# A change to a kernel

A Trainium2 kernel in raw Bass. Each change is traced through the code before it is run; then its result is given, and at the end why.

## The inputs

From the reference program:

~~~python
kernel_name = 'mk_sandwich_d2_jaxref_r8_40e147'
~~~

The reference program's inputs, by name, type and shape:

~~~text
L0_attn_x: float32 [2, 1024, 128]
L0_attn_w: float32 [128]
L0_attn_u: float32 [128]
L0_attn_rk: float32 [128]
L0_attn_rv: float32 [128]
L0_attn_rr: float32 [128]
L0_attn_crk: float32 [128]
L0_attn_crr: float32 [128]
L0_attn_Wk: float32 [128, 128]
L0_attn_Wv: float32 [128, 128]
L0_attn_Wr: float32 [128, 128]
L0_attn_Wck: float32 [512, 128]
L0_attn_Wcv: float32 [128, 512]
L0_attn_Wcr: float32 [128, 128]
L0_attn_ln1_g: float32 [128]
L0_attn_ln1_b: float32 [128]
L0_attn_ln2_g: float32 [128]
L0_attn_ln2_b: float32 [128]
L0_ffn_wf: float32 [128, 128]
L0_ffn_uf: float32 [128, 128]
L0_ffn_bf: float32 [128]
L0_ffn_wi: float32 [128, 128]
L0_ffn_ui: float32 [128, 128]
L0_ffn_bi: float32 [128]
L0_ffn_wc: float32 [128, 128]
L0_ffn_uc: float32 [128, 128]
L0_ffn_bc: float32 [128]
L0_ffn_wo: float32 [128, 128]
L0_ffn_uo: float32 [128, 128]
L0_ffn_bo: float32 [128]
L0_ffn_in_c: float32 [128]
L1_attn_Wq: float32 [128, 128]
L1_attn_bq: float32 [128]
L1_attn_Wk: float32 [128, 128]
L1_attn_bk: float32 [128]
L1_attn_Wv: float32 [128, 128]
L1_attn_bv: float32 [128]
L1_attn_Wo: float32 [128, 128]
L1_attn_bo: float32 [128]
L1_ffn_w_router: float32 [8, 128]
L1_ffn_w_gate: float32 [8, 352, 128]
L1_ffn_w_up: float32 [8, 352, 128]
L1_ffn_w_down: float32 [8, 128, 352]
~~~

## The kernel

This version passes the check below. Parts that the changes do not touch are left out, as marked.

~~~python
from contextlib import ExitStack
import concourse.bass as bass
from concourse import mybir
ALU = mybir.AluOpType
ACT = mybir.ActivationFunctionType
AXX = mybir.AxisListType.X
F32 = mybir.dt.float32
BF16 = mybir.dt.bfloat16
I32 = mybir.dt.int32
U32 = mybir.dt.uint32
B, T, C = 2, 1024, 128
P = 128
NT = B * T // P
TB = T // P
CH = 512
NCH = B * T // CH
QPB = T // CH
TPC = CH // P
H, D = 16, 8
HG = 4
# ... lines 21 to 23 left out
NF = FIP // P
LN_EPS = 1e-5
# ... lines 26 to 36 stand in the diff
STK = D * NP6
NPT = 16
GROUPS = B * NG
ROUNDS = GROUPS * QPB
UNITS = TB * HG
NU = ROUNDS * UNITS
NSIDE = HG * TPC * QPB
# ... lines 44 to 50 left out
MROW = 96
def sandwich_kernel(nc, x_in, wt_in, vec_in, rows_in, cos_in, sin_in, wg_in, wu_in, wd_in, wrt_in, out):
    ctx = ExitStack()
    with ctx:
        def sb(name, shape, dt=F32):
            return ctx.enter_context(nc.sbuf_tensor(name, shape, dt))
        sems = {}
        def S(name):
            if name not in sems:
                sems[name] = ctx.enter_context(nc.semaphore(name))
            return sems[name]
        X = sb("X", [P, NT, C])
        XN = sb("XN", [P, NT, C])
        TM = sb("TM", [P, NT, C])
        CT = sb("CT", [P, B * T])
        XS = sb("XS", [P, B, T + 1])
# ... lines 67 to 75 stand in the diff
        WU = sb("WU", [P, E, FI])
        WD = sb("WD", [P, E, NF, C])
        WRT = sb("WRT", [P, E])
        ST = sb("ST", [P, NT, 6])
        MV = sb("MV", [P, NT, 2])
        RS = sb("RS", [P, NT])
        RS2 = sb("RS2", [P, NT])
# ... lines 83 to 91 left out
        bank = [ps01[0][:, :], ps01[1][:, :], PSP[0][:, 0:CH], PSP[0][:, CH:], PSP[1][:, 0:CH], PSP[1][:, CH:],
                ps67[0][:, :], ps67[1][:, :]]
        def blk(name):
            k = BLOCKS.index(name)
            return WT[:, k * P:(k + 1) * P]
# ... lines 97 to 105 stand in the diff
            return v
        Kc = [arena(0 + 4 * b, T) for b in range(B)]
        Vc = [arena(8 + 4 * b, T) for b in range(B)]
        SR = [arena(16 + 4 * b, T) for b in range(B)]
        DD = [arena(24 + 4 * b, T) for b in range(B)]
        EA = [arena(32 + 4 * b, T) for b in range(B)]
        EB = [arena(40 + 4 * b, T) for b in range(B)]
        MM = [arena(48 + 5 * b, T + 1) for b in range(B)]
        SS = [arena(58 + 5 * b, T + 1) for b in range(B)]
# ... lines 115 to 120 stand in the diff
        FG = [arena(0 + 2 * k, CH) for k in range(4)]
        IGT = [arena(8 + 2 * k, CH) for k in range(4)]
        GG = [arena(16 + 2 * k, CH) for k in range(4)]
        CST = [arena(24 + 4 * k, T) for k in range(2)]
        HH = arena(40, B * T).rearrange("p (i c) -> p i c", c=C)
        VS = ARENA[:, 0:32 * 256].rearrange("p (i h e) -> p i h e", h=H, e=32)
        PT = [arena(32 + 2 * k, CH) for k in range(NPT)]
        RT1 = [arena(32 + 2 * k, CH) for k in range(4)]
        RT2 = [arena(40 + 2 * k, CH) for k in range(4)]
        PARTS = [ARENA[:, (48 + 3 * k) * 256:(51 + 3 * k) * 256].bitcast(BF16).rearrange("p (s t) -> p s t", s=3)
                 for k in range(4)]
        QS = ARENA[:, 64 * 256:80 * 256].bitcast(BF16).rearrange("p (s q h t) -> p s q h t", s=2, q=QPB, h=HG)
        KS = ARENA[:, 80 * 256:96 * 256].bitcast(BF16).rearrange("p (s h t) -> p s h t", s=2, h=HG)
        OT = XN
        XSF = XS[:, :, :].rearrange("p b t -> p (b t)")
# ... lines 136 to 138 left out
        PO = XSF[:, 2 * CH:4 * CH].rearrange("p (i c) -> p i c", c=C)
# ... lines 140 to 147 left out
        QD = nc.dram_tensor("q_stacks", (P, NP6, B * T), BF16, kind="Internal").ap()
        KD = nc.dram_tensor("k_stacks", (P, NP6, B * T), BF16, kind="Internal").ap()
# ... lines 150 to 158 left out
        YK = [arena(52 + 8 * k, B * T // 2 * 2).rearrange("p (i c) -> p i c", c=C) for k in range(2)]
# ... lines 160 to 187 left out
        for rnd in range(ROUNDS):
# ... lines 189 to 204 left out
        class Steps:
            def __init__(self, eng, name):
                self.eng, self.sem, self.n = eng, S(name), 0
            def __call__(self, ins):
                ins.then_inc(self.sem, 1)
                self.n += 1
            def sync(self):
                self.eng.wait_ge(self.sem, self.n)
        @block.sync
        def _(sp):
            xv = x_in.rearrange("b (i p) c -> b p i c", p=P)
            n0 = BLOCKS.index("wf") * P
            sp.dma_start(X[:, 0:TB, :], xv[0]).then_inc(S("x_loaded0"), 16)
            sp.dma_start(VEC[:, :], vec_in).then_inc(S("vec_loaded"), 16)
            sp.dma_start(WT[:, 0:n0], wt_in[:, 0:n0]).then_inc(S("w1_loaded"), 16)
            sp.dma_start(X[:, TB:NT, :], xv[1]).then_inc(S("x_loaded1"), 16)
            sp.dma_start(WT[:, n0:], wt_in[:, n0:]).then_inc(S("w2_loaded"), 16)
            sp.dma_start(ROW[:, :], rows_in).then_inc(S("w2_loaded"), 16)
            sp.dma_start(COS[:, :], cos_in).then_inc(S("rope_loaded"), 16)
            sp.dma_start(SIN[:, :], sin_in).then_inc(S("rope_loaded"), 16)
            sp.dma_start(WG[:, :, :], wg_in).then_inc(S("moe_loaded"), 16)
            sp.dma_start(WU[:, :, :], wu_in).then_inc(S("moe_loaded"), 16)
            sp.dma_start(WD[:, :, :, :], wd_in).then_inc(S("moe_loaded"), 16)
            sp.dma_start(WRT[:, :], wrt_in).then_inc(S("moe_loaded"), 16)
            def load_stacks(g):
                b, h0, slot = g // NG, g % NG * HG, g % 2
                if g == 0:
                    sp.wait_ge(S("stacks_cleared"), 1)
                for k in range(4):
                    sp.wait_ge(S(f"parts_stored{k}"), 48 * (b + 1))
                v = KD.rearrange("(h d) s t -> h (d s) t", d=D)[h0:h0 + HG, :, b * T:(b + 1) * T]
                sp.dma_start(KS[0:STK, slot, :, :], v.rearrange("h r t -> r h t")).then_inc(S(f"stacks_loaded{slot}"), 16)
# ... lines 237 to 241 left out
            def place_maxima(rnd):
                sp.wait_ge(*side_used(("maxima", rnd)))
                dst = QS[MROW:MROW + 3, rnd // QPB % 2, rnd % QPB, :, :].rearrange("p h (t q) -> p (h t) q", q=P)
                sp.dma_start(dst, M3T[:, :]).then_inc(S("maxima_placed"), 16)
            for n in range(2 * NCH):
                c, side = n // 2, n % 2
                sp.wait_ge(S("parts_ready"), n + 1)
                ts = slice(c * CH, (c + 1) * CH)
                src, dst = PARTS[n % 4], (QD, KD)[side]
                at = 0
                for k in (3, 2, 1):
# ... lines 253 to 256 left out
                    sp.dma_start(dst[:, at:at + k, ts], s1).then_inc(S(f"parts_stored{n % 4}"), 16)
# ... lines 258 to 262 left out
            for g in range(GROUPS):
# ... lines 264 to 266 left out
                if g + 2 < GROUPS:
                    sp.wait_ge(S("scores_filled"), QPB * UNITS * (g + 1))
# ... lines 269 to 275 stand in the diff
            yd = YD[0:NPAIR, :].rearrange("(k i p) c -> k p i c", k=2, p=P)
            for b in range(B):
                ts = slice(b * TB, (b + 1) * TB)
                for k in range(2):
# ... lines 280 to 286 stand in the diff
        def _(pool):
            st = Steps(pool, "pool_steps")
            st(pool.memset(XS[:, :, 0:1], 0.0))
            for b in range(B):
                st(pool.memset(MM[b][:, 0:1], NEG))
                st(pool.memset(SS[b][:, 0:1], 1.0))
                last = pool.memset(AA[b][:, 0:1], 0.0)
                if b == B - 1:
# ... lines 295 to 314 stand in the diff
            pool.memset(KS[MROW:MROW + 3, :, :, :], 1.0).then_inc(S("stacks_cleared"), 1)
            pool.wait_ge(S("stacks_cleared"), 1)
            pool.wait_ge(S("h_filled"), NCH)
# ... lines 318 to 323 stand in the diff
                pool.tensor_tensor(t2, t1, parts[:, 0, :], ALU.subtract).then_inc(S("rest_ready"), 1)
                pool.wait_ge(S("part1_ready"), n + 1)
                pool.tensor_tensor(parts[:, 2, :], t2, parts[:, 1, :], ALU.subtract).then_inc(S("parts_ready"), 1)
            def split_maxima(rnd):
                pool.wait_ge(S("maxima_found"), rnd + 1)
                st(pool.tensor_scalar(MQ[:, :], MQ[:, :], -1.0, None, ALU.mult))
# ... lines 330 to 338 left out
                pool.tensor_tensor(M3[:, 2, :], MR[:, :], M3[:, 1, :], ALU.subtract).then_inc(S("maxima_ready"), 1)
            def place_output(rnd):
                pool.wait_ge(S("denominators_ready"), rnd + 1)
                b, h0, i0 = rnd // QPB // NG, rnd // QPB % NG * HG, (rnd // QPB // NG * QPB + rnd % QPB) * TPC
                dst = OT[:, i0:i0 + TPC, h0 * D:(h0 + HG) * D].rearrange("p t (j d) -> p t j d", d=D)
                pool.tensor_tensor(dst, OC[rnd % 2][:, :, :, 0:D],
                                   RDEN[:, rnd % 2, :, :].unsqueeze(3).to_broadcast([P, TPC, HG, D]), ALU.mult)\
                    .then_inc(S("output_placed"), 1)
# ... lines 347 to 354 stand in the diff
                if s < NS:
                    if s >= NX:
# ... lines 357 to 359 left out
                if s >= LAG:
                    t = s - LAG
# ... lines 362 to 367 stand in the diff
            def stats(tiles, src):
                for i in tiles:
                    st(dve.bn_stats(ST[:, i, :], src(i)))
                st.sync()
# ... lines 372 to 378 stand in the diff
                st.sync()
                st(dve.tensor_scalar(g, v.bitcast(I32), 1, None, ALU.logical_shift_right))
# ... lines 381 to 399 stand in the diff
            def tm(i):
# ... lines 401 to 422 stand in the diff
                stats(tiles, xt)
                rsqrt(RS, var_of(tiles), tiles)
                r1, r2 = RS[:, tiles[0]:tiles[-1] + 1], RS2[:, tiles[0]:tiles[-1] + 1]
                nd = ND[:, tiles[0]:tiles[-1] + 1]
                st(dve.tensor_tensor(nd, r1, r1, ALU.mult))
                st.sync()
# ... lines 429 to 441 stand in the diff
                st(dve.tensor_tensor(DD[b], MM[b][:, 0:T], Kc[b], ALU.subtract))
                st.sync()
                st(dve.tensor_scalar(EA[b], DD[b], 0.0, None, ALU.min))
                dve.tensor_scalar(EB[b], DD[b], 0.0, None, ALU.max).then_inc(S(f"d_ready{b}"), 1)
            for b in range(B):
                dve.wait_ge(S(f"ab_exp{b}"), 1)
                dve.tensor_tensor_scan(SS[b][:, 1:], EA[b], EB[b], 1.0, ALU.mult, ALU.add)\
                   .then_inc(S(f"s_ready{b}"), 1)
            for b in range(B):
                dve.wait_ge(S(f"log_s{b}"), 1)
                st(dve.tensor_tensor(DD[b], DD[b], Kc[b], ALU.add))
                st.sync()
                st(dve.tensor_scalar(EA[b], DD[b], 0.0, None, ALU.min))
# ... lines 455 to 461 stand in the diff
                st.sync()
                st(dve.tensor_tensor(EA[b], AA[b][:, 0:T], Vc[b], ALU.subtract))
            for b in range(B):
                dve.wait_ge(S(f"sig_z{b}"), 1)
                dve.wait_ge(S("kvr_evacuated"), 6 * b + 6)
                st.sync()
                st(dve.tensor_tensor(EA[b], EA[b], SG[b], ALU.mult))
                st.sync()
# ... lines 470 to 477 stand in the diff
                    v = XN[:, c * TPC:(c + 1) * TPC, :]
# ... lines 479 to 486 stand in the diff
                o = OUT1[:, c * TPC:(c + 1) * TPC, :]
                dve.tensor_tensor(o, SCR[c % 2].rearrange("p (i c) -> p i c", c=C),
                                  bank[4 + c % 2][:, :].rearrange("p (i c) -> p i c", c=C), ALU.mult)\
                   .then_inc(S("vc_used"), 1)
# ... lines 491 to 503 stand in the diff
                    st.sync()
                    add_ln(c // QPB - 1, lambda i: OUT1[:, i, :], f"l_in_ready{c // QPB - 1}")
            dve.wait_ge(S("uc0_ready"), 1)
            dve.tensor_tensor(GB0[:, 0:3], bank[7][:, 0:3], VEC[:, VECS.index("bf"):VECS.index("bf") + 3],
                              ALU.add).then_inc(S("gate_bias_ready"), 1)
            for t in range(B):
                for q in range(QPB):
# ... lines 511 to 514 left out
                    if t == 0:
                        st.sync()
                        dve.scalar_tensor_tensor(out=new, in0=FG[k], scalar=vec("in_c"), in1=IGT[k], op0=ALU.mult,
                                                 op1=ALU.add).then_inc(S("cell_ready"), 1)
                    else:
                        st(dve.tensor_tensor(FG[k], FG[k], CST[0][:, q * CH:(q + 1) * CH], ALU.mult))
                        st.sync()
                        dve.tensor_tensor(new, FG[k], IGT[k], ALU.add).then_inc(S("cell_ready"), 1)
# ... lines 523 to 526 left out
            for c in range(NCH):
                cs = slice(c % QPB * CH, (c % QPB + 1) * CH)
                for side in range(2):
# ... lines 530 to 541 left out
                    dve.tensor_tensor(t1, t1, t2, ALU.add).then_inc(S("roped"), 1)
# ... lines 543 to 547 left out
            def whole_maxima(rnd):
                for k in range(NRING):
                    dve.wait_ge(*side_used(("scores", rnd, HG - 1, TPC - 1 - (k + 1) // 2, (k + 1) % 2)))
# ... lines 551 to 558 left out
            for u in range(-AHEAD, NU + 1):
                for op in at_unit.get(u, ()):
                    if op[0] == "scores":
                        _, rnd, j, qt, kk = op
# ... lines 563 to 577 left out
            for b in range(B):
                ts = slice(b * TB, (b + 1) * TB)
# ... lines 580 to 600 left out
            for b in range(B):
                ts = slice(b * TB, (b + 1) * TB)
# ... lines 603 to 694 left out
            for b in range(B):
                ts = slice(b * TB, (b + 1) * TB)
# ... lines 697 to 701 left out
        def _(act):
            for c in range(NCH):
                b, q = c // QPB, c % QPB
                act.wait_ge(S("xa_transposed"), c + 1)
                if c == 0:
                    act.wait_ge(S("vec_loaded"), 16)
# ... lines 708 to 714 stand in the diff
                   .then_inc(S("kvr_evacuated"), 1)
            for b in range(B):
# ... lines 717 to 721 left out
                act.activation(Kc[b], SS[b][:, 0:T], ACT.Ln).then_inc(S(f"log_s{b}"), 1)
            for b in range(B):
# ... lines 724 to 733 stand in the diff
                act.activation(XS[:, b, 1 + q * CH:1 + (q + 1) * CH], bank[4 + c][:, :], ACT.Identity,
                               bias=vec("b2"), scale=vec("g2")).then_inc(S("xb_evacuated"), 1)
            for c in range(NCH):
                for j in range(4):
                    m = 4 * c + j
                    act.wait_ge(S("kc_filled"), m + 1)
# ... lines 740 to 745 stand in the diff
                act.activation(SCR[c % 2], bank[6 + c % 2][:, :], ACT.Sigmoid).then_inc(S("cr_sigmoid"), 1)
            act.wait_ge(S("gate_bias_ready"), 1)
            for b in range(B):
                for q in range(QPB):
                    c = QPB * b + q
                    act.wait_ge(S("l_transposed"), c + 1)
                    act.activation(CT[:, c * CH:(c + 1) * CH], bank[c][:, :], ACT.Identity)\
                       .then_inc(S("l_evacuated"), 1)
                for q in range(QPB):
                    for g in range(3):
                        n = 6 * b + 3 * q + g
                        act.wait_ge(S("gates_filled"), n + 1)
                        dst = (FG, IGT, GG)[g][QPB * b + q]
                        bias = GB0[:, g:g + 1] if b == 0 else vec(("bf", "bi", "bc")[g])
# ... lines 760 to 775 left out
            for c in range(NCH):
                act.wait_ge(S("a_transposed"), c + 1)
                act.activation(CT[:, c * CH:(c + 1) * CH], bank[7][:, :], ACT.Identity).then_inc(S("a_evacuated"), 1)
# ... lines 779 to 789 left out
            def take_side(op):
# ... lines 791 to 803 left out
                elif op[0] == "turn":
                    c = op[1]
                    ins = act.activation(CT[:, c * CH:(c + 1) * CH], o[:, :], ACT.Identity)
# ... lines 807 to 813 stand in the diff
            def evacuate(rnd):
                act.wait_ge(S("av_steps"), TB * (rnd + 1))
# ... lines 816 to 835 left out
            for c in range(NCH):
                act.wait_ge(S("m_transposed"), c + 1)
                act.activation(CT[:, c * CH:(c + 1) * CH], bank[3 + c][:, :], ACT.Identity).then_inc(S("m_evacuated"), 1)
            for b in range(B):
                act.wait_ge(S("logit_gap"), b + 1)
                ts = slice(b * TB, (b + 1) * TB)
                act.activation(W12[:, 1, ts], W12[:, 1, ts], ACT.Exp).then_inc(S("gap_exp"), 1)
# ... lines 843 to 862 left out
        def _(pe):
            def transposes(src, c, dst, sem):
                for j in range(TPC):
                    ins = pe.transpose(dst[:, j * P:(j + 1) * P], src(c * TPC + j), ident)
                ins.then_inc(S(sem), 1)
            def tm(i):
                return TM[:, i, :]
# ... lines 870 to 889 stand in the diff
                if b == 0:
                    pe.wait_ge(S("kvr_evacuated"), 12)
                for q in range(QPB):
# ... lines 893 to 924 stand in the diff
                if c >= 2:
                    pe.wait_ge(S("vc_used"), c - 1)
                for i in range(TPC):
                    for j in range(4):
                        ins = pe.matmul(bank[4 + c % 2][:, i * P:(i + 1) * P], KC[(4 * c + j) % 8][:, i * P:(i + 1) * P],
                                        blk(f"wcv{j}"), start=j == 0, stop=j == 3)
                ins.then_inc(S("vc_ready"), 1)
            for c in range(NCH + 1):
                if c < NCH:
                    kc_in(c)
# ... lines 935 to 940 stand in the diff
            ins.then_inc(S("uc0_ready"), 1)
            pe.wait_ge(S("relu_done"), 4 * NCH)
# ... lines 943 to 949 stand in the diff
                    c = QPB * b + q
                    pe.wait_ge(S("l_evacuated"), c + 1)
                    if b == 1:
                        pe.wait_ge(S("cell_ready"), q + 1)
                    for g, (wn, un) in enumerate((("wf", "uf"), ("wi", "ui"), ("wc", "uc"))):
# ... lines 955 to 958 left out
                        ins = pe.matmul(o, blk(wn), CT[:, c * CH:(c + 1) * CH], start=True, stop=b == 0)
                        if b == 1:
                            ins = pe.matmul(o, blk(un), CST[0][:, q * CH:(q + 1) * CH], start=False, stop=True)
                        ins.then_inc(S("gates_filled"), 1)
# ... lines 963 to 974 stand in the diff
                    pe.wait_ge(S("a_evacuated"), c)
                transposes(tm, c, bank[7], "a_transposed")
            def qk_in(c):
                pe.wait_ge(S("a_evacuated"), c + 1)
                for k, name in enumerate(("aq", "aqr", "ak", "akr")):
                    m = 4 * c + k
                    if m >= 7:
                        pe.wait_ge(S("qk_used"), m - 6)
# ... lines 983 to 989 stand in the diff
                    turn_a(QPB * b + q)
                for q in range(QPB):
                    qk_in(QPB * b + q)
# ... lines 993 to 1002 stand in the diff
            def side(op):
# ... lines 1004 to 1006 left out
                else:
                    pe.wait_ge(S("v_ready"), NCH)
                o = side_bank(op)
                if op[0] == "scores":
                    _, rnd, j, qt, kk = op
# ... lines 1012 to 1020 left out
                elif op[0] == "output":
                    pe.wait_ge(S("o_evacuated"), op[1] + 1)
                    for t in range(TPC):
                        ins = pe.transpose(o[:, t * P:(t + 1) * P], OE[:, t * P:(t + 1) * P], ident)
                elif op[0] == "turn":
                    c = op[1]
                    pe.wait_ge(S("output_placed"), NG * QPB * (c // QPB + 1))
                    for t in range(TPC):
                        ins = pe.transpose(o[:, t * P:(t + 1) * P], OT[:, c * TPC + t, :], ident)
# ... lines 1030 to 1040 stand in the diff
                g = rnd // QPB
                if u % UNITS == 0:
# ... lines 1043 to 1066 left out
            weigh(NU // HG - 1)
            for op in at_unit[NU]:
# ... lines 1069 to 1075 stand in the diff
                pe.wait_ge(S("m_evacuated"), NCH)
                for i in range(b * TB, (b + 1) * TB):
                    ins = pe.matmul(bank[(7, 3)[b]][:, (i % TB) * E:(i % TB + 1) * E], CT[:, i * P:(i + 1) * P], WRT[:, :],
# ... lines 1079 to 1083 left out
            pe.matmul(bank[1][:, 0:NT * E], blk("ones"), chosen, start=True, stop=True).then_inc(S("counts_filled"), 1)
# ... lines 1085 to 1128 left out
def _laid_out(f):
# ... lines 1130 to 1132 left out
    turn = (np.arange(C) // D) * D + (np.arange(C) % D + D // 2) % D
    w = {"wk": f[a + "Wk"].T, "wv": f[a + "Wv"].T, "wr": f[a + "Wr"].T, "wcr": f[a + "Wcr"].T,
         "wf": f[l + "wf"].T, "wi": f[l + "wi"].T, "wc": f[l + "wc"].T, "uf": f[l + "uf"].T, "ui": f[l + "ui"].T,
         "uc": f[l + "uc"].T, "wo": f[l + "wo"].T, "uo": f[l + "uo"].T, "aq": f[n + "Wq"].T, "aqr": f[n + "Wq"][turn].T,
         "ak": f[n + "Wk"].T, "akr": f[n + "Wk"][turn].T, "av": f[n + "Wv"].T, "ao": f[n + "Wo"].T,
         "ident": np.eye(C, dtype=np.float32)}
# ... lines 1139 to 1146 stand in the diff
    part, pair = np.arange(P)[:, None], np.arange(2 * NT)[None]
    w["slots"] = np.zeros((C, C), np.float32)
    w["slots"][:, 0:NSP] = 1 + NPAIR + np.arange(NSP)[None] * P + part
    w["slots"][:, NSP:NSP + 2 * NT] = 1 + pair * P + part
    v = {"w": f[a + "w"], "u": f[a + "u"], "rk": f[a + "rk"], "rv": f[a + "rv"], "rr": f[a + "rr"],
# ... lines 1152 to 1160 stand in the diff
    sign = np.where(np.arange(D) < D // 2, -1.0, 1.0).astype(np.float32)[:, None]
    wd = np.zeros((C, E, NF, C), np.float32)
    down = f["L1_ffn_w_down"]
    for j in range(NF):
        part = down[:, :, j * C:(j + 1) * C]
        wd[:part.shape[2], :, j, :] = part.transpose(2, 0, 1)
    return {
# ... lines 1168 to 1171 left out
        "cos": np.tile(np.cos(ang).astype(np.float32), (H, 1)),
        "sin": np.tile((np.sin(ang) * sign).astype(np.float32), (H, 1)),
# ... lines 1174 to 1192 left out
~~~

## The check

Each version is built for the chip and then run in the instruction-level simulator with its race detector on. The run must end, and the outputs must be finite and agree with the reference within bounds. A version can fail by a data race, a semaphore race, a deadlock, NaN or inf, wrong values, a read of memory that it has not written, or a refusal by the build. The simulator fills memory that was never written with NaN and refuses most reads of bytes that still belong to an earlier tile. The race detector takes semaphore waits and drains, with what follows from them, as order. Queue order serves between TensorE's matmuls and transposes, except in the row-tile case below; on another engine it does not order a compute instruction's write after an earlier compute instruction's read, whatever the distance. It also counts as data races, when nothing orders them, two engines on one PSUM bank and 32-partition quadrant, reads included; two matmuls from different row tiles of one tiling mode into one bank and quadrant; and two Pool instructions in which different Q7 cores both read or both write the same 16 partitions, the cores being counted from each operand's start partition. A wait on an engine's compute instruction covers its earlier compute instructions. Most reads of SBUF or PSUM bytes last written under another tensor's name are refused, padding included.

## Change 1, to the kernel above

~~~diff
--- before.py
+++ after.py
@@ -26,11 +26,12 @@
 NEG = -1e38
 SCALE = float(D) ** -0.5
 BLOCKS = ["wk", "wv", "wr", "wcr", "wck0", "wck1", "wck2", "wck3", "wcv0", "wcv1", "wcv2", "wcv3", "ident",
-          "wf", "wi", "wc", "uf", "ui", "uc", "wo", "uo", "aq", "aqr", "ak", "akr", "av", "ao", "row0",
+          "wf", "wi", "wc", "uf", "ui", "uc", "wo", "uo", "aq", "aqr", "ak", "akr", "av", "ao", "rows3",
           "ones", "tri", "iota", "slots"]
 VECS = ["w", "u", "rk", "rv", "rr", "crk", "crr", "g1", "b1", "g2", "b2", "bf", "bi", "bc", "in_c",
-        "bq", "bqr", "bk", "bkr"]
+        "bq", "bqr", "bk", "bkr", "e0", "e1", "e2"]
 ROWS = ["bo", "bv", "bao"]
+NPOOL = 2
 Q_PART = (0, 0, 0, 1, 1, 2)
 K_PART = (0, 1, 2, 0, 1, 0)
 NP6 = len(Q_PART)
@@ -67,9 +68,11 @@
         WT = sb("WT", [P, len(BLOCKS) * P])
         VEC = sb("VEC", [P, len(VECS)])
         ROW = sb("ROW", [P, len(ROWS) * P])
-        OMV = sb("OMV", [P, 8])
-        WMA = sb("WMA", [P, 8 * P])
-        WMB = sb("WMB", [P, 8 * P])
+        OMV = sb("OMV", [P, 1])
+        BP = sb("BP", [P, 3, len(ROWS) * P], BF16)
+        BR = sb("BR", [P, len(ROWS) * P])
+        BST = sb("BST", [P, len(ROWS) * P], BF16)
+        R3 = sb("R3", [P, P], BF16)
         COS = sb("COS", [P, T])
         SIN = sb("SIN", [P, T])
         WG = sb("WG", [P, E, FI])
@@ -97,9 +100,9 @@
         def vec(name):
             k = VECS.index(name)
             return VEC[:, k:k + 1]
-        def row(name):
+        def bias(name):
             k = ROWS.index(name)
-            return ROW[:, k * P:(k + 1) * P]
+            return BST[:, k * P:(k + 1) * P].unsqueeze(1).to_broadcast([P, TPC, P])
         ident = blk("ident")
         def arena(kib, n, dt=F32):
             v = ARENA[:, kib * 256:kib * 256 + n]
@@ -115,6 +118,9 @@
         AA = [arena(68 + 5 * b, T + 1) for b in range(B)]
         SG = [arena(78 + 4 * b, T) for b in range(B)]
         RL = [arena(86 + 2 * k, CH) for k in range(4)]
+        XDF = arena(94, CH)
+        XM = [arena(78 + 2 * k, CH) for k in range(8)]
+        XKR = [arena(68 + 2 * k, CH) for k in range(8)]
         KC = [arena(2 * k, CH) for k in range(8)]
         SCR = [arena(24 + 2 * k, CH) for k in range(2)]
         OUT1 = arena(32, B * T).rearrange("p (i c) -> p i c", c=C)
@@ -269,7 +275,7 @@
                     load_stacks(g + 2)
             xd = XD.rearrange("(i p) c -> p i c", p=P)
             for b in range(B):
-                sp.wait_ge(S(f"m_in_ready{b}"), 1)
+                sp.wait_ge(S(f"m_in_ready{b}"), 2)
                 sp.dma_start(xd[:, b * TB:(b + 1) * TB, :], TM[:, b * TB:(b + 1) * TB, :]).then_inc(S("m_stored"), 16)
             for k in range(NX):
                 sp.wait_ge(S(f"written{k}"), 16 * len(range(k, NS, NX)))
@@ -280,7 +286,7 @@
                     sp.dma_start(YK[k][:, ts, :], yd[k][:, ts, :]).then_inc(S(f"y_loaded{b}"), 16)
             ov = out.rearrange("b (i p) c -> b p i c", p=P)
             for b in range(B):
-                sp.wait_ge(S(f"x_done{b}"), 1)
+                sp.wait_ge(S(f"x_done{b}"), 2)
                 sp.dma_start(ov[b], X[:, b * TB:(b + 1) * TB, :]).then_inc(S("out_stored"), 16)
             sp.wait_ge(S("out_stored"), 32)
         @block.gpsimd
@@ -295,20 +301,60 @@
                     last.then_inc(S("scan_starts_set"), 1)
                 else:
                     st(last)
-            pool.wait_ge(S("vec_loaded"), 16)
-            pool.wait_ge(S("w1_loaded"), 16)
-            for k, name in enumerate(("rk", "rv", "rr", "crr", "crk")):
-                st(pool.tensor_scalar(OMV[:, k:k + 1], vec(name), -1.0, 1.0, ALU.mult, ALU.add))
-            st.sync()
-            for k, name in enumerate(("rk", "rv", "rr", "crr")):
-                pool.tensor_scalar(WMA[:, k * P:(k + 1) * P], WT[:, k * P:(k + 1) * P], vec(name), None, ALU.mult)
-                pool.tensor_scalar(WMB[:, k * P:(k + 1) * P], WT[:, k * P:(k + 1) * P], OMV[:, k:k + 1], None,
-                                   ALU.mult).then_inc(S("mix_scaled"), 1)
-            pool.tensor_scalar(WMA[:, 4 * P:8 * P], WT[:, 4 * P:8 * P], vec("crk"), None, ALU.mult)
-            pool.tensor_scalar(WMB[:, 4 * P:8 * P], WT[:, 4 * P:8 * P], OMV[:, 4:5], None,
-                               ALU.mult).then_inc(S("mix_scaled"), 1)
             pool.wait_ge(S("w1_loaded"), 16)
             pool.tensor_copy(IDB[:, :], ident).then_inc(S("ident_bf16"), 1)
+            def scale_tiles(dst, src, lo, hi, r, sem):
+                shape = [P, hi - lo, C]
+                st(pool.tensor_tensor(dst[:, lo:hi, :], src, MV[:, lo:hi, 0].unsqueeze(2).to_broadcast(shape),
+                                      ALU.subtract))
+                st.sync()
+                pool.tensor_tensor(dst[:, lo:hi, :], dst[:, lo:hi, :], r[:, lo:hi].unsqueeze(2).to_broadcast(shape),
+                                   ALU.mult).then_inc(S(sem), 1)
+            def theirs(b):
+                return (b + 1) * TB - NPOOL, (b + 1) * TB
+            norms, halves = [0], [0]
+            def normalise_rest(b, src, sem):
+                norms[0] += 1
+                pool.wait_ge(S("norm_ready"), norms[0])
+                lo, hi = theirs(b)
+                at = 0 if src is PO else b * TB
+                scale_tiles(TM, src[:, lo - b * TB + at:hi - b * TB + at, :], lo, hi, RS, sem)
+            def add_ln_rest(b, src, nxt):
+                ts = slice(*theirs(b))
+                normalise_rest(b, src, "pool_normed")
+                halves[0] += 1
+                pool.wait_ge(S("pool_normed"), halves[0])
+                pool.tensor_tensor(X[:, ts, :], X[:, ts, :], TM[:, ts, :], ALU.add)\
+                    .then_inc(S("pool_added") if nxt else S(f"x_done{b}"), 1)
+                if nxt:
+                    normalise_rest(b, X, nxt)
+            for b in range(B):
+                norms[0] += 1
+                pool.wait_ge(S("norm_ready"), norms[0])
+                lo, hi = theirs(b)
+                scale_tiles(TM, X[:, lo:hi, :], lo, hi, RS2, f"xa_ready{b}")
+                lo = b * TB
+                scale_tiles(XN, X[:, lo:hi, :], lo, hi, RS, f"xn_ready{b}")
+            pool.wait_ge(S("w2_loaded"), 32)
+            st(pool.tensor_copy(R3[:, :], blk("rows3")))
+            st(pool.tensor_copy(BP[:, 0, :], ROW[:, :]))
+            st.sync()
+            st(pool.tensor_tensor(BR[:, :], ROW[:, :], BP[:, 0, :], ALU.subtract))
+            st.sync()
+            st(pool.tensor_copy(BP[:, 1, :], BR[:, :]))
+            st.sync()
+            st(pool.tensor_tensor(BP[:, 2, :], BR[:, :], BP[:, 1, :], ALU.subtract))
+            st.sync()
+            for k in range(3):
+                st(pool.tensor_scalar(BP[:, k, :], BP[:, k, :], vec(f"e{k}"), None, ALU.mult))
+            st.sync()
+            st(pool.tensor_tensor(BST[:, :], BP[:, 0, :], BP[:, 1, :], ALU.add))
+            st.sync()
+            pool.tensor_tensor(BST[:, :], BST[:, :], BP[:, 2, :], ALU.add).then_inc(S("biases_ready"), 1)
+            for b in range(B):
+                normalise_rest(b, XN, f"xb_ready{b}")
+            for b in range(B):
+                add_ln_rest(b, OUT1, f"l_in_ready{b}")
             pool.wait_ge(S("kc_ready"), 4 * NCH)
             st(pool.memset(ARENA[:, 64 * 256:96 * 256], 0.0))
             st.sync()
@@ -318,6 +364,8 @@
             st(pool.memset(ARENA[:, 0:32 * 256], 0.0))
             st.sync()
             pool.memset(VS[:, :, :, D:D + 1], 1.0).then_inc(S("v_cleared"), 1)
+            for b in range(B):
+                add_ln_rest(b, HH, f"a_in_ready{b}")
             for n in range(2 * NCH):
                 t1, t2, parts = RT1[n % 4], RT2[n % 4], PARTS[n % 4]
                 pool.wait_ge(S("part0_ready"), n + 1)
@@ -347,8 +395,11 @@
             split_maxima(0)
             for rnd in range(1, ROUNDS):
                 split_maxima(rnd)
+                if rnd == ROUNDS - 1:
+                    add_ln_rest(0, PO, "m_in_ready0")
                 place_output(rnd - 1)
             place_output(ROUNDS - 1)
+            add_ln_rest(1, PO, "m_in_ready1")
             pool.wait_ge(S("m_stored"), 32)
             pool.wait_ge(S("slots_ready"), 1)
             for s in range(NS + LAG):
@@ -362,6 +413,8 @@
                     pool.wait_ge(S("tile_scaled"), t + 1)
                     pool.indirect_dma_start(YD, bass.IndirectOffsetOnAxis(SIX[:, t:t + 1], 0), YG[t % NX], None)\
                         .then_inc(S(f"written{t % NX}"), 16)
+            for b in range(B):
+                add_ln_rest(b, YK[0], None)
         @block.vector
         def _(dve):
             st = Steps(dve, "dve_steps")
@@ -372,7 +425,7 @@
                 for i in tiles:
                     st(dve.bn_aggr(MV[:, i, :], ST[:, i, :]))
                 st.sync()
-            def rsqrt(dst, var, tiles):
+            def rsqrt(dst, var, tiles, sem=None):
                 lo, hi = tiles[0], tiles[-1] + 1
                 v, g, d, y = NV[:, lo:hi], NI[:, lo:hi], ND[:, lo:hi], dst[:, lo:hi]
                 st(dve.tensor_scalar(v, var, LN_EPS, None, ALU.add))
@@ -381,19 +434,27 @@
                 st.sync()
                 st(dve.tensor_scalar(y.bitcast(I32), g, -1.0, float(0x5F3759DF), ALU.mult, ALU.add))
                 st.sync()
-                for _ in range(3):
+                for k in range(3):
                     st(dve.tensor_tensor(d, y, y, ALU.mult))
                     st.sync()
                     st(dve.scalar_tensor_tensor(out=d, in0=d, scalar=-0.5, in1=v, op0=ALU.mult, op1=ALU.mult))
                     st.sync()
-                    st(dve.scalar_tensor_tensor(out=y, in0=d, scalar=1.5, in1=y, op0=ALU.add, op1=ALU.mult))
-                    st.sync()
+                    ins = dve.scalar_tensor_tensor(out=y, in0=d, scalar=1.5, in1=y, op0=ALU.add, op1=ALU.mult)
+                    if sem and k == 2:
+                        ins.then_inc(S(sem), 1)
+                    else:
+                        st(ins)
+                        st.sync()
             def var_of(tiles):
                 return MV[:, tiles[0]:tiles[-1] + 1, 1]
-            def scaled(tiles, dst, src, r, sem=None):
-                for i in tiles:
-                    ins = dve.tensor_scalar(dst(i), src(i), MV[:, i, 0:1], r[:, i:i + 1], ALU.subtract, ALU.mult)
-                    if sem and i == tiles[-1]:
+            norms = [0]
+            def normalise(tiles, src, r, sem=None):
+                norms[0] += 1
+                dve.wait_ge(S("norm_ready"), norms[0])
+                own = tiles[:-NPOOL]
+                for i in own:
+                    ins = dve.tensor_scalar(TM[:, i, :], src(i), MV[:, i, 0:1], r[:, i:i + 1], ALU.subtract, ALU.mult)
+                    if sem and i == own[-1]:
                         ins.then_inc(S(sem), 1)
                     else:
                         st(ins)
@@ -401,22 +462,43 @@
                 return TM[:, i, :]
             def xt(i):
                 return X[:, i, :]
+            added = [0]
             def add_ln(b, src, nxt):
                 tiles = range(b * TB, (b + 1) * TB)
+                own, rest = tiles[:-NPOOL], tiles[-NPOOL:]
                 stats(tiles, src)
-                rsqrt(RS, var_of(tiles), tiles)
-                scaled(tiles, tm, src, RS)
-                st.sync()
-                ins = dve.tensor_tensor(X[:, tiles[0]:tiles[-1] + 1, :], X[:, tiles[0]:tiles[-1] + 1, :],
-                                        TM[:, tiles[0]:tiles[-1] + 1, :], ALU.add)
+                rsqrt(RS, var_of(tiles), tiles, "norm_ready")
+                normalise(tiles, src, RS)
+                st.sync()
+                xs = X[:, own[0]:own[-1] + 1, :]
+                ins = dve.tensor_tensor(xs, xs, TM[:, own[0]:own[-1] + 1, :], ALU.add)
                 if nxt is None:
                     ins.then_inc(S(f"x_done{b}"), 1)
                     return
                 st(ins)
                 st.sync()
-                stats(tiles, xt)
-                rsqrt(RS, var_of(tiles), tiles)
-                scaled(tiles, tm, xt, RS, nxt)
+                for i in own:
+                    st(dve.bn_stats(ST[:, i, :], xt(i)))
+                added[0] += 1
+                dve.wait_ge(S("pool_added"), added[0])
+                for i in rest:
+                    st(dve.bn_stats(ST[:, i, :], xt(i)))
+                st.sync()
+                for i in tiles:
+                    st(dve.bn_aggr(MV[:, i, :], ST[:, i, :]))
+                st.sync()
+                rsqrt(RS, var_of(tiles), tiles, "norm_ready")
+                normalise(tiles, xt, RS, nxt)
+            def difference(c):
+                b, q = c // QPB, c % QPB
+                st.sync()
+                st(dve.tensor_tensor(XDF, XS[:, b, 1 + q * CH:1 + (q + 1) * CH], XS[:, b, q * CH:(q + 1) * CH],
+                                     ALU.subtract))
+                st.sync()
+            def mixed(dst, c, name, sem):
+                b, q = c // QPB, c % QPB
+                dve.scalar_tensor_tensor(out=dst, in0=XDF, scalar=vec(name), in1=XS[:, b, q * CH:(q + 1) * CH],
+                                         op0=ALU.mult, op1=ALU.add).then_inc(S(sem), 1)
             for b in range(B):
                 tiles = range(b * TB, (b + 1) * TB)
                 dve.wait_ge(S(f"x_loaded{b}"), 16)
@@ -429,13 +511,21 @@
                 st(dve.tensor_tensor(nd, nd, var_of(tiles), ALU.mult))
                 st.sync()
                 rsqrt(RS2, nd, tiles)
-                st(dve.tensor_tensor(r2, r2, r1, ALU.mult))
-                st.sync()
-                scaled(tiles, tm, xt, RS2, f"xa_ready{b}")
-                scaled(tiles, lambda i: XN[:, i, :], xt, RS)
+                dve.tensor_tensor(r2, r2, r1, ALU.mult).then_inc(S("norm_ready"), 1)
+                normalise(tiles, xt, RS2, f"xa_ready{b}")
+                for c in range(QPB * b, QPB * (b + 1)):
+                    dve.wait_ge(S("xa_evacuated"), c + 1)
+                    if c >= 1:
+                        dve.wait_ge(S("mixed_kvr"), 3 * c)
+                    difference(c)
+                    for kind, name in enumerate(("rk", "rv", "rr")):
+                        n = 3 * c + kind
+                        if n >= 8:
+                            dve.wait_ge(S("kvr_filled"), n - 7)
+                        mixed(XM[n % 8], c, name, "mixed_kvr")
             dve.wait_ge(S("scan_starts_set"), 1)
             for b in range(B):
-                dve.wait_ge(S("kvr_evacuated"), 6 * b + 2)
+                dve.wait_ge(S("kvr_evacuated"), 6 * b + 4)
                 st(dve.tensor_tensor_scan(MM[b][:, 1:], Kc[b], VEC[:, 0:1].to_broadcast([P, T]), NEG,
                                           ALU.max, ALU.add))
                 st.sync()
@@ -455,7 +545,7 @@
                 dve.tensor_scalar(EB[b], DD[b], 0.0, None, ALU.max).then_inc(S(f"z_ready{b}"), 1)
             for b in range(B):
                 dve.wait_ge(S(f"e_exp{b}"), 1)
-                dve.wait_ge(S("kvr_evacuated"), 6 * b + 4)
+                dve.wait_ge(S("kvr_evacuated"), 6 * b + 5)
                 st(dve.tensor_tensor(EB[b], EB[b], Vc[b], ALU.mult))
                 st.sync()
                 st(dve.tensor_tensor_scan(AA[b][:, 1:], EA[b], EB[b], 0.0, ALU.mult, ALU.add))
@@ -470,8 +560,9 @@
                 st(dve.tensor_tensor(EA[b], EA[b], Vc[b], ALU.add))
                 st.sync()
                 dve.tensor_tensor(EB[b], EA[b], SR[b], ALU.mult).then_inc(S(f"y_ready{b}"), 1)
-            for b in range(B):
+            def residual(b):
                 tiles = range(b * TB, (b + 1) * TB)
+                dve.wait_ge(S(f"xn_ready{b}"), 1)
                 for q in range(QPB):
                     c = QPB * b + q
                     dve.wait_ge(S("y_transposed"), c + 1)
@@ -479,8 +570,23 @@
                     st(dve.tensor_tensor(v, v, bank[c][:, :].rearrange("p (i c) -> p i c", c=C), ALU.add))
                 st.sync()
                 stats(tiles, lambda i: XN[:, i, :])
-                rsqrt(RS, var_of(tiles), tiles)
-                scaled(tiles, tm, lambda i: XN[:, i, :], RS, f"xb_ready{b}")
+            def channel_input(c):
+                dve.wait_ge(S("xb_evacuated"), c + 1)
+                if c >= 1:
+                    dve.wait_ge(S("mixed_cm"), 2 * c)
+                difference(c)
+                for kind, name in enumerate(("crk", "crr")):
+                    mixed(XKR[2 * c + kind], c, name, "mixed_cm")
+            for b in range(B):
+                tiles = range(b * TB, (b + 1) * TB)
+                residual(b)
+                if b == 1:
+                    channel_input(0)
+                    channel_input(1)
+                rsqrt(RS, var_of(tiles), tiles, "norm_ready")
+                normalise(tiles, lambda i: XN[:, i, :], RS, f"xb_ready{b}")
+            channel_input(2)
+            channel_input(3)
             def mix_out(c):
                 dve.wait_ge(S("cr_sigmoid"), c + 1)
                 dve.wait_ge(S("vc_ready"), c + 1)
@@ -491,13 +597,6 @@
                 dve.wait_ge(S("vc_used"), c + 1)
                 st(dve.tensor_tensor(o, o, XN[:, c * TPC:(c + 1) * TPC, :], ALU.add))
             for c in range(NCH + 1):
-                if c < NCH:
-                    for j in range(4):
-                        m = 4 * c + j
-                        dve.wait_ge(S("relu_done"), m + 1)
-                        if m >= 8:
-                            dve.wait_ge(S("vc_ready"), c - 1)
-                        dve.tensor_tensor(KC[m % 8], RL[m % 4], RL[m % 4], ALU.mult).then_inc(S("kc_ready"), 1)
                 if c >= 1:
                     mix_out(c - 1)
                 if c in (QPB, 2 * QPB):
@@ -708,7 +807,7 @@
                 act.activation(XS[:, b, 1 + q * CH:1 + (q + 1) * CH], bank[c][:, :], ACT.Identity,
                                bias=vec("b1"), scale=vec("g1")).then_inc(S("xa_evacuated"), 1)
             for n in range(12):
-                b, kind, q = n // 6, n % 6 // 2, n % 2
+                b, q, kind = n // 6, n % 6 // 3, n % 3
                 act.wait_ge(S("kvr_filled"), n + 1)
                 dst = (Kc, Vc, SR)[kind][b][:, q * CH:(q + 1) * CH]
                 act.activation(dst, bank[(4 + n) % 8][:, :], ACT.Sigmoid if kind == 2 else ACT.Identity)\
@@ -724,10 +823,10 @@
                 act.wait_ge(S(f"z_ready{b}"), 1)
                 act.activation(EA[b], EA[b], ACT.Exp)
                 act.activation(EB[b], EB[b], ACT.Exp, scale=-1.0).then_inc(S(f"e_exp{b}"), 1)
-            act.mul(OMV[:, 5:6], vec("u"), -1.0).then_inc(S("minus_u"), 1)
+            act.mul(OMV[:, 0:1], vec("u"), -1.0).then_inc(S("minus_u"), 1)
             act.wait_ge(S("minus_u"), 1)
             for b in range(B):
-                act.activation(SG[b], DD[b], ACT.Sigmoid, bias=OMV[:, 5:6]).then_inc(S(f"sig_z{b}"), 1)
+                act.activation(SG[b], DD[b], ACT.Sigmoid, bias=OMV[:, 0:1]).then_inc(S(f"sig_z{b}"), 1)
             for c in range(NCH):
                 b, q = c // QPB, c % QPB
                 act.wait_ge(S("xb_transposed"), c + 1)
@@ -740,6 +839,10 @@
                     if m >= 4:
                         act.wait_ge(S("kc_ready"), m - 3)
                     act.activation(RL[m % 4], bank[m % 4][:, :], ACT.Relu).then_inc(S("relu_done"), 1)
+                    if m >= 8:
+                        act.wait_ge(S("vc_ready"), c - 1)
+                    act.wait_ge(S("relu_done"), m + 1)
+                    act.activation(KC[m % 8], RL[m % 4], ACT.Square).then_inc(S("kc_ready"), 1)
                 act.wait_ge(S("cr_filled"), c + 1)
                 if c >= 2:
                     act.wait_ge(S("vc_used"), c - 1)
@@ -807,7 +910,7 @@
                 else:
                     c = op[1]
                     if c == QPB:
-                        act.wait_ge(S("m_in_ready0"), 1)
+                        act.wait_ge(S("m_in_ready0"), 2)
                     ins = act.activation(PO[:, c % QPB * TPC:(c % QPB + 1) * TPC, :].rearrange("p i c -> p (i c)"),
                                          o[:, :], ACT.Identity)
                 ins.then_inc(side_used(op)[0], 1)
@@ -870,20 +973,18 @@
             pe.wait_ge(S("w1_loaded"), 16)
             n = 0
             for b in range(B):
-                pe.wait_ge(S(f"xa_ready{b}"), 1)
+                pe.wait_ge(S(f"xa_ready{b}"), 2)
                 for q in range(QPB):
                     transposes(tm, QPB * b + q, bank[QPB * b + q], "xa_transposed")
-                for kind in range(3):
-                    pe.wait_ge(S("mix_scaled"), kind + 1)
-                    for q in range(QPB):
-                        pe.wait_ge(S("xa_evacuated"), QPB * b + q + 1)
+                for q in range(QPB):
+                    for name in ("wk", "wv", "wr"):
+                        pe.wait_ge(S("mixed_kvr"), n + 1)
                         if n >= 8:
                             pe.wait_ge(S("kvr_evacuated"), n - 7)
-                        o = bank[(4 + n) % 8][:, :]
-                        pe.matmul(o, WMA[:, kind * P:(kind + 1) * P], XS[:, b, 1 + q * CH:1 + (q + 1) * CH],
-                                  start=True, stop=False)
-                        pe.matmul(o, WMB[:, kind * P:(kind + 1) * P], XS[:, b, q * CH:(q + 1) * CH],
-                                  start=False, stop=True).then_inc(S("kvr_filled"), 1)
+                        if n == 6:
+                            pe.wait_ge(S("xa_evacuated"), NCH)
+                        pe.matmul(bank[(4 + n) % 8][:, :], blk(name), XM[n % 8], start=True, stop=True)\
+                          .then_inc(S("kvr_filled"), 1)
                         n += 1
             for b in range(B):
                 pe.wait_ge(S(f"y_ready{b}"), 1)
@@ -893,32 +994,24 @@
                     transposes(lambda i: EB[b][:, (i - b * TB) * P:(i - b * TB + 1) * P], QPB * b + q,
                                bank[QPB * b + q], "y_transposed")
             for b in range(B):
-                pe.wait_ge(S(f"xb_ready{b}"), 1)
+                pe.wait_ge(S(f"xb_ready{b}"), 2)
                 for q in range(QPB):
                     transposes(tm, QPB * b + q, bank[4 + QPB * b + q], "xb_transposed")
             def kc_in(c):
-                b, q = c // QPB, c % QPB
-                pe.wait_ge(S("xb_evacuated"), c + 1)
+                pe.wait_ge(S("mixed_cm"), 2 * c + 2)
                 for j in range(4):
                     m = 4 * c + j
-                    if m == 0:
-                        pe.wait_ge(S("mix_scaled"), 5)
                     if m >= 4:
                         pe.wait_ge(S("relu_done"), m - 3)
-                    k = 4 + j
-                    pe.matmul(bank[m % 4][:, :], WMA[:, k * P:(k + 1) * P], XS[:, b, 1 + q * CH:1 + (q + 1) * CH],
-                              start=True, stop=False)
-                    pe.matmul(bank[m % 4][:, :], WMB[:, k * P:(k + 1) * P], XS[:, b, q * CH:(q + 1) * CH],
-                              start=False, stop=True).then_inc(S("kc_filled"), 1)
+                    pe.matmul(bank[m % 4][:, :], blk(f"wck{j}"), XKR[2 * c], start=True, stop=True)\
+                      .then_inc(S("kc_filled"), 1)
                 if c == 0:
                     pe.wait_ge(S("xb_evacuated"), NCH)
                 if c >= 2:
                     pe.wait_ge(S("cr_sigmoid"), c - 1)
                 for i in range(TPC):
-                    o = bank[6 + c % 2][:, i * P:(i + 1) * P]
-                    at = q * CH + i * P
-                    pe.matmul(o, XS[:, b, 1 + at:1 + at + P], WMA[:, 3 * P:4 * P], start=True, stop=False)
-                    ins = pe.matmul(o, XS[:, b, at:at + P], WMB[:, 3 * P:4 * P], start=False, stop=True)
+                    ins = pe.matmul(bank[6 + c % 2][:, i * P:(i + 1) * P], XKR[2 * c + 1][:, i * P:(i + 1) * P],
+                                    blk("wcr"), start=True, stop=True)
                 ins.then_inc(S("cr_filled"), 1)
             def kc_out(c):
                 pe.wait_ge(S("kc_ready"), 4 * c + 4)
@@ -935,6 +1028,7 @@
                 if c >= 1:
                     kc_out(c - 1)
             pe.wait_ge(S("w2_loaded"), 32)
+            pe.wait_ge(S("biases_ready"), 1)
             pe.wait_ge(S("cr_sigmoid"), NCH)
             for g, name in enumerate(("uf", "ui", "uc")):
                 ins = pe.matmul(bank[7][:, g:g + 1], blk(name), vec("in_c"), start=True, stop=True)
@@ -943,7 +1037,7 @@
             pe.wait_ge(S("vc_used"), NCH)
             pe.wait_ge(S("gate_bias_ready"), 1)
             for b in range(B):
-                pe.wait_ge(S(f"l_in_ready{b}"), 1)
+                pe.wait_ge(S(f"l_in_ready{b}"), 2)
                 for q in range(QPB):
                     transposes(tm, QPB * b + q, bank[QPB * b + q], "l_transposed")
                 for q in range(QPB):
@@ -963,12 +1057,13 @@
             for c in range(NCH):
                 q = c % QPB
                 pe.wait_ge(S("cell_ready"), QPB + q + 1)
+                pe.matmul(bank[c][:, :], R3[:, :], bias("bo"), start=True, stop=False)
                 for i in range(TPC):
                     o = bank[c][:, i * P:(i + 1) * P]
                     at = q * CH + i * P
-                    pe.matmul(o, blk("row0"), row("bo"), start=True, stop=False)
                     pe.matmul(o, CT[:, c * CH + i * P:c * CH + (i + 1) * P], blk("wo"), start=False, stop=False)
-                    ins = pe.matmul(o, CST[1][:, at:at + P], blk("uo"), start=False, stop=True)
+                    ins = pe.matmul(o, CST[1][:, at:at + P], blk("uo"), start=False,
+                                    stop=i == TPC - 1)
                 ins.then_inc(S("h_filled"), 1)
             def turn_a(c):
                 if c >= 1:
@@ -983,7 +1078,7 @@
                     pe.matmul(bank[m % 7][:, :], blk(name), CT[:, c * CH:(c + 1) * CH], start=True, stop=True)\
                       .then_inc(S("qk_filled"), 1)
             for b in range(B):
-                pe.wait_ge(S(f"a_in_ready{b}"), 1)
+                pe.wait_ge(S(f"a_in_ready{b}"), 2)
                 if b == 0:
                     pe.wait_ge(S("h_ready"), NCH)
                 for q in range(QPB):
@@ -993,10 +1088,11 @@
             for c in range(NCH):
                 m = 4 * NCH + c
                 pe.wait_ge(S("qk_used"), m - 6)
+                pe.matmul(bank[m % 7][:, :], R3[:, :], bias("bv"), start=True, stop=False)
                 for i in range(TPC):
                     o = bank[m % 7][:, i * P:(i + 1) * P]
-                    pe.matmul(o, blk("row0"), row("bv"), start=True, stop=False)
-                    ins = pe.matmul(o, CT[:, c * CH + i * P:c * CH + (i + 1) * P], blk("av"), start=False, stop=True)
+                    ins = pe.matmul(o, CT[:, c * CH + i * P:c * CH + (i + 1) * P], blk("av"), start=False,
+                                    stop=i == TPC - 1)
                 ins.then_inc(S("v_filled"), 1)
             pe.wait_ge(S("qk_used"), 4 * NCH)
             pe.wait_ge(S("ident_bf16"), 1)
@@ -1030,11 +1126,11 @@
                 else:
                     c = op[1]
                     pe.wait_ge(*side_used(("turn", c)))
+                    pe.matmul(o[:, :], R3[:, :], bias("bao"), start=True, stop=False)
                     for i in range(TPC):
                         oi = o[:, i * P:(i + 1) * P]
-                        pe.matmul(oi, blk("row0"), row("bao"), start=True, stop=False)
                         ins = pe.matmul(oi, CT[:, c * CH + i * P:c * CH + (i + 1) * P], blk("ao"), start=False,
-                                        stop=True)
+                                        stop=i == TPC - 1)
                 ins.then_inc(S("side_filled"), 1)
             def scores(u):
                 rnd, kt, j = u // UNITS, u % UNITS // HG, u % HG
@@ -1069,7 +1165,7 @@
                 side(op)
             pe.wait_ge(S("moe_loaded"), 64)
             for b in range(B):
-                pe.wait_ge(S(f"m_in_ready{b}"), 1)
+                pe.wait_ge(S(f"m_in_ready{b}"), 2)
                 for q in range(QPB):
                     transposes(tm, QPB * b + q, bank[3 + QPB * b + q], "m_transposed")
             for b in range(B):
@@ -1139,8 +1235,8 @@
     for j in range(4):
         w[f"wck{j}"] = f[a + "Wck"].T[:, j * C:(j + 1) * C]
         w[f"wcv{j}"] = f[a + "Wcv"].T[j * C:(j + 1) * C]
-    w["row0"] = np.zeros((C, C), np.float32)
-    w["row0"][0] = 1.0
+    w["rows3"] = np.zeros((C, C), np.float32)
+    w["rows3"][0:3] = 1.0
     w["ones"] = np.ones((C, C), np.float32)
     w["tri"] = np.triu(np.ones((C, C), np.float32), 1)
     w["iota"] = np.tile(np.arange(C, dtype=np.float32), (C, 1))
@@ -1152,9 +1248,10 @@
          "crk": f[a + "crk"], "crr": f[a + "crr"], "g1": f[a + "ln1_g"], "b1": f[a + "ln1_b"], "g2": f[a + "ln2_g"],
          "b2": f[a + "ln2_b"], "bf": f[l + "bf"], "bi": f[l + "bi"], "bc": f[l + "bc"], "in_c": f[l + "in_c"],
          "bq": f[n + "bq"], "bqr": f[n + "bq"][turn], "bk": f[n + "bk"], "bkr": f[n + "bk"][turn]}
+    v.update({f"e{k}": np.eye(C, dtype=np.float32)[k] for k in range(3)})
     rows = np.zeros((C, len(ROWS) * C), np.float32)
     for k, b in enumerate((f[l + "bo"], f[n + "bv"], f[n + "bo"])):
-        rows[0, k * C:(k + 1) * C] = b
+        rows[0:3, k * C:(k + 1) * C] = b
     inv = (1.0 / 10000.0 ** (np.arange(0, D, 2, dtype=np.float32) / np.float32(D))).astype(np.float32)
     ang = np.arange(T, dtype=np.float32)[:, None] * inv[None, :]
     ang = np.concatenate([ang, ang], 1).T
~~~

### Trace

1. The hunks, in order.
 - Constants: block `rows3` replaces `row0`; `e0..e2` join VECS; `NPOOL = 2`.
 - Tensors: OMV shrinks, WMA and WMB go; BP, BR, BST, R3 arrive. `bias` replaces `row`.
 - Arena: XDF at 94 KiB, XM at 78..94, XKR at 68..84.
 - SP: `m_in_ready` and `x_done` now wait for 2.
 - Pool: the weight scaling and its `vec_loaded` wait go. It builds the biases, normalises two tiles of each half, and writes all of XN.
 - DVE: `normalise`, the split `add_ln`, `difference`/`mixed`, `residual`, `channel_input`; the squares leave.
 - ACT: kvr order, the Square into KC, OMV column 0.
 - PE: single mixed matmuls, waits of 2, one 512-column bias matmul per bank.
 - Host: `rows3`, `e`, the rows.

2. Space: WMA and WMB free 8192 bytes per partition. BP 2304, BR 1536, BST 768 and R3 256 take 4864, so the total falls. XDF ends at 96 KiB, and the existing memset `ARENA[:, 64 * 256:96 * 256]` reaches the same end.

3. First DVE loop. For b=0, `normalise` takes tiles 0..5 and Pool 6..7; both raise `xa_ready0`, so PE's wait of 2 needs both. ACT evacuates c=0 and 1, and DVE mixes n=0..5 without a `kvr_filled` wait. PE puts n=4 and 5 in banks 0 and 1. Can that overwrite an unread transpose? `mixed_kvr` 5 follows DVE's wait `xa_evacuated` 2, so those banks are drained. At b=1 the transposes use banks 2 and 3, and n=6 waits for `xa_evacuated` 4. DVE n=8 waits for `kvr_filled` 1, and n=11 for 4, both already on their way. No cycle appears.

4. The first column of XS comes from a Pool memset that no DVE wait names. The path is `xa_evacuated`, from ACT, from PE's `xa_ready0` at 2, which needs Pool's later increment. A wait on Pool covers its earlier memset. VEC for `rk` follows ACT's `vec_loaded` wait on the same path.

5. Pool dropped `vec_loaded` yet reads `vec("e0")`. Before that it waits for `norm_ready` 2. DVE raises 2 only after b=0's mixing, which waited on ACT's evacuations, and these wait for `vec_loaded`. The read is ordered.

6. kvr order: for each b the sequence is k, v, r, k, v, r. Kc is whole after 6b+4, Vc after 6b+5, SR after 6b+6. The DVE waits match. The formula (current minus previous) times rk plus previous equals the old pair of products.

7. Scratch reuse. XDF is rewritten at c≥1 only after `mixed_kvr` 3c or `mixed_cm` 2c. At channel c=0 there is no direct wait on the twelfth mix, but DVE has waited `kvr_evacuated` 12, which follows PE's `mixed_kvr` 12. XM (78..94) meets SG and RL: ACT writes those after evacuating all twelve products. XKR (68..84) meets AA and SG: their DVE readers are under `st`, and `difference` starts with `st.sync()`.

8. Norm counters. DVE raises `norm_ready` 1,2 for the input, 3,4 for XN, 5..8 for OUT1, and then the later norms, two per half and one for the final; Pool counts the same sequence. Could DVE overwrite MV or RS while Pool reads? In `add_ln` the second bn_aggr follows `pool_added`. `residual` first waits for `xn_ready`. OUT1's statistics follow `vc_ready`, hence `xb_ready` at 2. Pool's second write of TM follows a `norm_ready` raised after its own `pool_added`. The X tiles that the two engines add into are disjoint.

9. `channel_input(0)` and `(1)` precede b=1's rsqrt. They need `xb_evacuated` 2, which depends on `xb_ready0`: DVE finished b=0, and from DVE Pool needs only `norm_ready` 3. PE's kc_in(0) waits `mixed_cm` 2, after `residual(0)` and `residual(1)` have read banks 0..3. Bank 6 is protected by `xb_evacuated` NCH.

10. Squares on ACT: Relu m, wait `relu_done` m+1, Square. m=4 waits `kc_ready` 1; m=8 waits `vc_ready` 1. PE issues kc_out(0) before kc_in(2), so that value comes; m=15 waits for 2. The KC bytes held Kc and Vc, whose DVE readers precede `xb_ready`.

11. Does Pool's memset of 64..96 KiB overtake PE's reads of XKR[7] (82..84)? `kc_ready` 16 alone does not cover the last `cr` matmuls. But Pool has first run `add_ln_rest(1, OUT1, ...)`, whose `norm_ready` follows mix_out(3) and thus `cr_sigmoid` 4, after `cr_filled` 4. Closed.

12. HH is overlaid by RT2. Pool's read of its tiles ends before `pool_added`, which DVE awaits in `add_ln` before the roping. PO for b=1 is written after ACT sees `m_in_ready0` at 2, after Pool's read of PO tiles 6..7. The final norm waits for `m_stored` 32 before Pool touches TM again.

13. Biases: rows 0..2 hold the bias and `e_k` keeps row k of part k, so BST rows are the three bf16 parts. R3 rows 0..2 are ones, so the fp32 sum restores the bias. R3 and BST are covered by `biases_ready`. `start=True` writes the whole bank, 512 fp32; the quarter matmuls then add. The Trainium skill's PSUM page gives one bank as the zero region, and accumulation where the bits are set, which fits. The moving operand repeats through a zero step in the free dimension; partitions stay in dim 0. Whether the builder compares [P, 512] with [P, 4, 128] by shape is not printed; the element counts agree. The local `bias` in ACT does not hide the function in PE.

14. Pool's `add_ln_rest(0, PO, ...)` sits after `split_maxima(15)` (ROUNDS = 16) and before place_output(14). It stalls if DVE enters that `add_ln` before the maxima of round 15, or needs output 14 first. The DVE lines that place that call are left out. ACT's projection for c=2 needs all outputs of b=1, so its wait of 2 lies after this point. No printed line closes a cycle.

15. Semaphores that DVE and Pool both raise (`xa_ready`, `xb_ready`, `l_in_ready`, `a_in_ready`, `m_in_ready`, `x_done`) are waited at their full total of 2, so no partial increment can satisfy them.

16. Weighing: no fault is certain. The riskiest new access is Pool's memset over XKR[7], closed by the wait on `norm_ready` after mix_out(3). The remaining doubts are the unseen place of DVE's PO norm (a deadlock) and the broadcast operand's shape (a refusal). The forecast is that the version passes.

Verdict before the run: it passes the check (chance of passing: 77 in 100).

### Result

The version passed the check.

## Why change 1 passed

A near version failed with a data race:

~~~text
PsumBankConflict: PSUM bank conflict (core 0): PE WRITE(banks2) and the earlier Activation READ(banks2) both use PSUM bank 3, partitions 0-31, and nothing orders them: the earlier instruction is Activation instruction #4 and engine PE is only synchronized with Activation instructions through #3.
Prior Instruction I-3642 : ACT Activation wait:S[xa_transposed]>=4 out=[dt.float32@XS_set+1538:[[2050, 128], [1, 512]]] in=[dt.float32@banks2_set+512:[[1024, 128], [1, 512]], dt.float32@VEC_set+8:[[22, 128], [1, 1]], dt.float32@VEC_set+7:[[22, 128], [1, 1]], 0] func=ActivationFunctionType.Identity  update:S[xa_evacuated]++1
[cut]
~~~

From that version to this one (the hunks that bear on the fault; 10 others are left out):

~~~diff
--- before.py
+++ after.py
@@ -988,4 +982,6 @@
                         if n >= 8:
                             pe.wait_ge(S("kvr_evacuated"), n - 7)
+                        if n == 6:
+                            pe.wait_ge(S("xa_evacuated"), NCH)
                         pe.matmul(bank[(4 + n) % 8][:, :], blk(name), XM[n % 8], start=True, stop=True)\
                           .then_inc(S("kvr_filled"), 1)
~~~

The easiest place to break is PE's reuse of the transpose banks by the mixed products. `bank[(4 + n) % 8]` gives bank 2 for n=6 and bank 3 for n=7, and ACT empties these as c=2 and c=3. The only other link is `mixed_kvr`: the mixes n=6..8 belong to c=2, before which DVE waits only for `xa_evacuated` 3. That covers bank 2 but not bank 3. `if n == 6: pe.wait_ge(S("xa_evacuated"), NCH)` asks for 4, and PE passes it before both writes.

The near version lacks those two lines. Its message names bank 3, the ACT read after `xa_transposed>=4` (c=3, the fourth evacuation), and PE ordered only through #3, which is the 3 that the mixes give. The PE instruction is cut off; it is likely the n=7 matmul. The 10 other hunks are not printed; they are left out as not bearing on the fault.

The deciding rule is that of the check and the message: two engines on one bank and quadrant need an order. The PSUM page states the same hazard for the chip (`PSUM_COLLISION`). Whether the near version would collide on a chip is not run.

The trace in hindsight. Step 3 decided it: it put the b=1 transposes in banks 2 and 3 and quoted that "n=6 waits for `xa_evacuated` 4", the line the near version lacks. It did not say that without this line n=7 has only 3 behind it, and step 16 ranked another access as riskiest.

The recounted numbers hold: 4864 bytes against 8192, `mixed_kvr` 5 after `xa_evacuated` 2, `kvr_filled` 1 and 4, 16 rounds.

Step 14 rested on left-out DVE lines, and step 13 left the broadcast shape open. The pass settles both for the simulator and the build: no deadlock, and the operand was accepted.

To carry over. When matmuls reuse PSUM banks that another engine still drains, count for each bank which evacuation the waits before its write really cover; an indirect wait through a third engine may reach one bank short.
